# A change to a kernel

A Trainium2 kernel in raw Bass. Each change is traced through the code before it is run; then its result is given, and at the end why.

## The inputs

From the reference program:

~~~python
kernel_name = 'mk_xattn_seq_d1_seqx_r2_432b35'
~~~

The reference program's inputs, by name, type and shape:

~~~text
x: float32 [16, 256, 512]
ctx_1024: float32 [16, 256, 512]
fside_BxSx2_0: float32 [16, 256, 2]
fside_BxS2x2_0: float32 [16, 256, 2]
mask_BxS2_bf1: bool [16, 256]
L0_xattn_q_norm_g: float32 [512]
L0_xattn_q_norm_b: float32 [512]
L0_xattn_kv_norm_g: float32 [512]
L0_xattn_kv_norm_b: float32 [512]
L0_xattn_in_proj_w: float32 [1536, 512]
L0_xattn_in_proj_b: float32 [1536]
L0_xattn_out_proj_w: float32 [512, 512]
L0_xattn_out_proj_b: float32 [512]
L0_xattn_spatial_scale: float32 [16]
L0_xattn_spatial_offset: float32 [16]
L0_xattn_mlp_norm_g: float32 [512]
L0_xattn_mlp_norm_b: float32 [512]
L0_xattn_mlp_w1: float32 [2048, 512]
L0_xattn_mlp_b1: float32 [2048]
L0_xattn_mlp_w2: float32 [512, 2048]
L0_xattn_mlp_b2: float32 [512]
~~~

## The kernel

This version passes the check below. Parts that the changes do not touch are left out, as marked.

~~~python
import itertools
from contextlib import ExitStack
import concourse.bass as bass
from concourse import mybir
F32 = mybir.dt.float32
F16 = mybir.dt.float16
U8 = mybir.dt.uint8
ALU = mybir.AluOpType
ACT = mybir.ActivationFunctionType
AX = mybir.AxisListType
P = 128
LN_EPS = 1e-05
# ... lines 13 to 23 left out
    def wait_ge(self, sem, value):
        if value > self.reached.get(id(sem), 0):
            self.reached[id(sem)] = value
            self.engine.wait_ge(sem, value)
def due(slot, first, every, count):
    k, rest = divmod(slot - first, every)
    return (k,) if rest == 0 and 0 <= k < count else ()
def build_block(nc, x, ctx, tok_xy, q_xy, mask, w_qkv, w_o, w_1, w_2, cols, b_o, b_2, sp_scale, sp_offset, out, w2_dram):
    B, L, D = x.shape
    T = ctx.shape[1]
    H = sp_scale.shape[1]
    HD = D // H
    FF = w_1.shape[1]
    KT = D // P
# ... lines 38 to 44 left out
    assert (B, L, T, D, HD, KT, HG, MT) == (16, 256, 256, 512, 32, 4, 4, 16)
    es = ExitStack()
    with es:
        ARENA, ARENA_END = 16512, 229344
        at, top = {}, [ARENA]
        def sb(name, shape, dt, off=None):
            size = mybir.dt.size(dt)
            for n in shape[1:]:
                size *= n
            if off is None:
                off = top[0]
                top[0] += (size + 31) // 32 * 32
                assert top[0] <= ARENA_END, (name, top[0])
            at[name] = off
            return nc.alloc_sbuf_tensor_at(name, shape, dt, offset=off)
# ... lines 60 to 82 left out
        inv = sb("inv", [P, 13], F32)
        gain = sb("gain", [P, 3, KT], F32)
        gain_1 = sb("gain_1", [P, 4, KT], F32)
        b_scale = sb("b_scale", [P, 2], F32)
        factor = sb("factor", [P, 5], F32)
        up_scale = sb("up_scale", [P, 4], F32)
        w_2_scale = sb("w_2_scale", [P, 4], F32)
        hid_norm = sb("hid_norm", [P, 2, 4], F32)
        hid_scale = sb("hid_scale", [P, 4], F32)
        one = sb("one", [P, 1], F32)
        bias_qkv = sb("bias_qkv", [P, 3 * KT], F32)
        bias_1 = sb("bias_1", [P, MT], F32)
        b_o_sb = sb("b_o", [P, D], F32)
        b_2_sb = sb("b_2", [P, D], F32)
        w_sec = [sb(f"w_{n}", [P, 2, KT, D], F16) for n in "qkvo"]
        w_1_sb = sb("w_1", [P, 2, KT, FF], F16)
        w_2_sb = sb("w_2", [P, W2_RING, 2, D], F16)
        raw = sb("raw", [P, 4, D], F32)
        x1_n = sb("x1_n", [P, D], F32)
        x_nat = sb("x_nat", [P, 2, 2, D], F16)
        xT = sb("xT", [P, XT_RING, 2, 2 * KT, P], F16)
        qk_parts = sb("qk_parts", [P, 3, 2, L], F16)
        stack = sb("stack", [P, STACK_RING, HPG, 2, L], F16)
        soft = sb("soft", [P, SOFT_RING, LC, T], F32)
        p_nat = sb("p_nat", [P, NAT_RING, 2, LC, T], F16)
        pT = sb("pT", [P, PT_RING, 2 * LC * TC, P], F16)
        v_parts = sb("v_parts", [P, 2, TC, 2, D], F16)
        dist = sb("dist", [P, DIST_RING, LC, T], F32)
        tok_rows = sb("tok_rows", [P, 2, T], F32)
        attnT = sb("attnT", [P, 2, 2, HG, L], F16)
        x1 = sb("x1", [P, X1_RING, D], F32)
        h_nat = sb("h_nat", [P, 2, 2, D], F16)
        hT = sb("hT", [P, 2, 2, 2 * KT, P], F16)
        u = sb("u", [P, U_RING, CH, L], F32)
        hid = sb("hid", [P, HID_RING, CH, 2, L], F16)
        w_stage = [sb(f"w_stage{i}", [P, KT, D], F32, at["w_1"] + i * KT * D * 4) for i in range(4)]
        c_stage = [sb(f"c_stage{i}", [P, KT, D], F32, off) for i, off in enumerate((at["u"], at["hid"], at["hT"]))]
        square_out = sb("square_out", [P, KT * D], F32, at["x1"])
# ... lines 121 to 127 stand in the diff
        cols_sq = sb("cols_sq", [P, cols.shape[1]], F32, at["x1"] + (KT + 1) * D * 4 + T)
        mask_row = sb("mask_row", [B, T], F16, at["x1"] + (KT + 1) * D * 4 + 2 * T)
        def bank(name):
            return es.enter_context(nc.psum_tensor(name, [P, 512], F32))
        ps_s = bank("ps_s")
        ps_pv = bank("ps_pv")
        ps_qk = bank("ps_qk")
        ps_vo = bank("ps_vo")
        ps_up = [bank("ps_up0"), bank("ps_up1")]
        ps_down = [bank("ps_down0"), bank("ps_down1")]
        def sem(name):
            return es.enter_context(nc.semaphore(name))
        def sems(name, count):
            return [sem(f"{name}{i}") for i in range(count)]
        DMA = 16
        G_Q, B_Q, G_KV, B_KV, B_IN, G_M, B_M, B_1 = 0, 4, 8, 12, 16, 28, 32, 36
        SEC_Q, SEC_K, SEC_V, SEC_O = range(4)
        ITEM, GROUP, BATCH = 1, HPG, H
        W1, W2 = range(2)
        N_CHUNKS = MT // CH
        FIRST = 32
        def by_scalar(i):
            return i < FIRST and i % 2 == 1
        def n_phi(i):
            return i + 1 - min(i + 1, FIRST) // 2
        UP = 31
        DOWN = UP + 6
        N_STEPS = B * MT
        FIRST_SLOT, LAST_SLOT = -32, DOWN + N_STEPS + 4
        s_cols, s_small, s_bo, s_b2, s_mask, s_id = [sem(n) for n in ("s_cols", "s_small", "s_bo", "s_b2", "s_mask", "s_id")]
        s_raw, s_st, s_ag, s_ve, s_rs, s_ap = sems("s_raw", 4), sem("s_st"), sem("s_ag"), sem("s_ve"), sem("s_rs"), sem("s_ap")
        s_xhi, s_xlo, s_xt = sem("s_xhi"), sem("s_xlo"), sems("s_xt", 4)
        s_qk, s_qkhi, s_qklo, s_stack = sem("s_qk"), sem("s_qkhi"), sem("s_qklo"), sems("s_stack", STACK_RING)
        s_v, s_vhi, s_vlo = sem("s_v"), sem("s_vhi"), sem("s_vlo")
        s_xy, s_sq, s_d2, s_dist, s_mrow = sem("s_xy"), sem("s_sq"), sem("s_d2"), sem("s_dist"), sem("s_mrow")
        s_bias, s_score, s_max, s_exp, s_one, s_inv, s_phi, s_plo = [
            sem(n) for n in ("s_bias", "s_score", "s_max", "s_exp", "s_one", "s_inv", "s_phi", "s_plo")]
# ... lines 165 to 176 left out
        s_mkept, s_tv, s_brow, s_bcol, s_brow_o, s_bo_all = sem("s_mkept"), sem("s_tv"), sem("s_brow"), sem("s_bcol"), sem("s_brow_o"), sem("s_bo_all")
        s_row, s_rowd, s_rowd_1 = sem("s_row"), sems("s_rowd", 3), sem("s_rowd_1")
        ID_ONES, ID_HALF, ID_FILL, ID_STACK = 1, 3, 4, 5
        AT = {SEC_K: 0, SEC_Q: 1, SEC_V: 2, SEC_O: 3}
# ... lines 181 to 209 left out
        for slot in range(FIRST_SLOT, LAST_SLOT):
# ... lines 211 to 222 left out
        ps_bias = {SEC_K: ps_down[0], SEC_Q: ps_down[1], SEC_V: ps_down[0]}
# ... lines 224 to 231 left out
        def at_tile(slot, steady, *early):
            for b, slots in enumerate(early):
                yield from ((b, n) for n in range(4) if slot == slots[n])
            for n in range(4):
                for b in due(slot, steady[n] + BATCH * len(early), BATCH, B - len(early)):
                    yield b + len(early), n
# ... lines 238 to 254 left out
        def qk_bias(G, which):
            sec = SEC_Q if which else SEC_K
            return bias_qkv[:, sec * KT + G % HG:sec * KT + G % HG + 1]
        def w_src(sec):
            src = w_o if sec == SEC_O else w_qkv[:, sec * D:(sec + 1) * D]
            return src.rearrange("(k p) n -> p k n", p=P)
        def c_src(n, k):
            if n < N_CHUNKS:
                return w_1[k * P:(k + 1) * P, n * D:(n + 1) * D]
# ... lines 264 to 271 left out
        def sync_program(engine):
# ... lines 273 to 297 left out
            def bias_turn(sec):
                gate.wait_ge(s_row, AT[sec] + 1)
                e.dma_start(bias_qkv[:, sec * KT:(sec + 1) * KT], (row_q if sec == SEC_Q else row_kv)[:]).then_inc(s_rowd[sec], DMA)
# ... lines 301 to 315 left out
            def h_turn(b, tt):
# ... lines 317 to 319 left out
                e.dma_start_transpose(hT[:, b % 2, tt, :, :], h_nat[:, tt, :, :].rearrange("p w d -> p (w d)")).then_inc(s_ht[tt], DMA)
            def load_residual(t):
# ... lines 322 to 327 left out
                e.dma_start(x1[:, ring, :], x_rows[t]).then_inc(s_res[ring], DMA)
# ... lines 329 to 333 left out
            def store_out(t):
                gate.wait_ge(s_out, t + 1)
                e.dma_start(out_rows[t], x1[:, t % X1_RING, :]).then_inc(s_store[t % X1_RING], DMA)
            def load_weight(sec):
                e.dma_start(w_stage[sec][:], w_src(sec)).then_inc(s_w[sec - SEC_V], DMA)
            def load_quarters(sec):
                for k in range(KT):
                    e.dma_start(w_stage[sec][:, k, :], w_src(sec)[:, k, :]).then_inc((s_wk if sec == SEC_K else s_wq)[k], DMA)
            def load_chunk(n, k):
                if n >= C_STAGES:
                    gate.wait_ge(s_wlo, n_piece(n - C_STAGES, k))
                    gate.wait_ge(s_brow, 3 + min(n - C_STAGES + 1, N_CHUNKS))
                e.dma_start(staged(n, k), c_src(n, k)).then_inc(s_wc[n % C_STAGES][k], DMA)
            def store_w2(s):
                gate.wait_ge(s_wlo, n_piece(N_CHUNKS, s))
                e.dma_start(w2_dram[s], w2_stage(s)).then_inc(s_w2st[s % W2_RING], DMA)
            def load_small():
                e.dma_start(scale_neg[:], sp_scale.to_broadcast([P, H])).then_inc(s_small, DMA)
                e.dma_start(offset_sb[:], sp_offset.to_broadcast([P, H])).then_inc(s_small, DMA)
                e.dma_start(q_neg[:], q_xy).then_inc(s_small, DMA)
            def load_mask():
                e.dma_start(mask_u8[:], mask).then_inc(s_mask, DMA)
            def load_out_bias():
                e.dma_start(b_o_sb[:], b_o.to_broadcast([P, D])).then_inc(s_bo, DMA)
            def load_mlp_bias():
                e.dma_start(b_2_sb[:], b_2.to_broadcast([P, D])).then_inc(s_b2, DMA)
            for slot in range(FIRST_SLOT, LAST_SLOT + 1):
                if slot == -32:
                    e.dma_start(cols_sb[:], cols).then_inc(s_cols, DMA)
                for sec, at_slot in ((SEC_K, -31), (SEC_Q, -29)):
                    if slot == at_slot:
                        load_quarters(sec)
                for sec, at_slot in ((SEC_V, -25), (SEC_O, -14)):
                    if slot == at_slot:
                        load_weight(sec)
                if slot == -28:
                    load_small()
                    load_mask()
                    load_coordinates(0)
                if slot == 0:
# ... lines 374 to 385 stand in the diff
                for i in due(slot, 4, ITEM, N_ITEMS):
                    p_turn(i)
                for b, n in at_tile(slot, (-18, -17, -9, -8), (-27, -26, -20, -19), (5, 6, 8, 9), (14, 15, 23, 24)):
                    x_turn(b, n)
                for tt in range(LC):
                    for b in due(slot, H_APPLY[tt] + 2, BATCH, B):
                        h_turn(b, tt)
                for s in due(slot, 20, ITEM, MT):
                    store_w2(s)
                for s in due(slot, DOWN - 2, ITEM, N_STEPS):
                    load_w2(s)
                for b, n in at_tile(slot, (-33, -32, -21, -20), (-32, -32, -30, -30), (-2, -1, 2, 3), (6, 7, 11, 12)):
                    load_tile(b, n)
                for b in after_first(slot, -4, 1):
                    load_coordinates(b)
                for tt in range(LC):
                    for b in due(slot, 18 + tt, BATCH, B):
                        load_residual(2 * b + tt)
                    for b in due(slot, DOWN + MT + 2 + tt, BATCH, B):
                        store_out(2 * b + tt)
                for step in due(slot, -6, ITEM, 2 * N_CHUNKS * KT):
                    load_chunk(*divmod(step, KT))
            for ring in range(X1_RING):
                last = (N_TILES - 1 - ring) // X1_RING
                e.wait_ge(s_store[ring], DMA * (last + 1))
        def tensor_program(engine):
            e, gate = engine, Gate(engine)
            def weight_bias(sec):
                gate.wait_ge(s_cols, DMA)
                b_ln = B_Q if sec == SEC_Q else B_KV
                if sec == SEC_V:
                    gate.wait_ge(s_row, ROW_K)
                for k in range(KT):
                    if sec == SEC_V:
                        gate.wait_ge(s_w[0], DMA)
                    else:
                        gate.wait_ge((s_wk if sec == SEC_K else s_wq)[k], DMA)
                    mm = e.matmul(ps_bias[sec][0:1, :], cols_sb[:, b_ln + k:b_ln + k + 1], w_stage[sec][:, k, :],
# ... lines 424 to 441 left out
            def total(w):
# ... lines 443 to 445 left out
                if w in (AT[SEC_V], AT[SEC_O]):
# ... lines 447 to 458 left out
            def qk_project():
                for G in range(N_HG):
                    b, hg = divmod(G, HG)
                    for which, sec in ((0, SEC_K), (1, SEC_Q)):
# ... lines 463 to 474 left out
            def vo_project():
                for use in vo_uses:
                    kind, b, tt = use
                    if kind == "v":
                        gate.wait_ge(s_xt[tt], DMA * (b + 1))
                        gate.wait_ge(s_wlo, AT[SEC_V] + 1)
# ... lines 481 to 484 left out
                    for k in range(KT):
                        for xp, wp in PASSES:
                            first, last = (k, xp, wp) == (0, 0, 0), (k, xp, wp) == (KT - 1,) + PASSES[-1]
                            if kind == "v":
                                mm = e.matmul(ps_vo[:], xT_of(b, 0)[:, tt, xp * KT + k, :],
                                              w_sec[SEC_V][:, wp, k, :], start=first, stop=last)
# ... lines 491 to 521 left out
                    gate.wait_ge(s_ht[tt], DMA * (b + 1))
                gate.wait_ge(s_wlo, n_piece(N_CHUNKS - 1, KT - 1))
                gate.wait_ge(s_u, s - 1)
                gate.wait_ge(s_n2, N_W)
                gate.wait_ge(s_bcol, BIAS_1)
                for k in range(KT):
                    for wp, xp in PASSES:
                        mm = e.matmul(ps_up[s % 2][:, 0:L], w_1_sb[:, wp, k, m * P:(m + 1) * P], hT[:, b % 2, :, xp * KT + k, :],
                                      start=(k, wp, xp) == (0, 0, 0), stop=(k, wp, xp) == (KT - 1,) + PASSES[-1])
                mm.then_inc(s_m1)
            def mlp_down(s):
                b, m = divmod(s, MT)
                chunk, i = divmod(s, CH)
                gate.wait_ge(s_hidlo, chunk + 1)
                gate.wait_ge(s_w2[s % W2_RING], DMA * (s // W2_RING + 1))
                gate.wait_ge(s_bo_all, 1)
                gate.wait_ge(s_wh, 2 * N_CHUNKS * KT)
                for tt in range(LC):
                    if m == 0:
                        gate.wait_ge(s_out, 2 * (b - 1) + tt + 1)
                    for hp, wp in PASSES:
                        mm = e.matmul(ps_down[tt][:], hid[:, chunk % HID_RING, i, hp, tt * P:(tt + 1) * P], w_2_sb[:, s % W2_RING, wp, :],
                                      start=(m == 0 and (hp, wp) == PASSES[0]), stop=(m == MT - 1 and (hp, wp) == PASSES[-1]))
                mm.then_inc(s_m2)
            def clear_rows():
                e.matmul(ps_bias_1[:], w_sec[SEC_K][:, HI, 0, 0:P], w_sec[SEC_K][:, HI, 0, :], start=True, stop=True)
            def warm(count):
                gate.wait_ge(s_id, ID_FILL)
                for _ in range(count):
                    e.matmul(ps_pv[:], fill[:, 0, 0:P], fill, start=True, stop=True)
            def keep_busy(bank, count):
                if bank is ps_down[0]:
                    gate.wait_ge(s_bo_all, 1)
                gate.wait_ge(s_wlo, AT[SEC_K] + 1)
                for _ in range(count):
                    e.matmul(bank[:], w_sec[SEC_K][:, HI, 0, 0:P], w_sec[SEC_K][:, HI, 0, :], start=True, stop=True)
            STEPS = KT * len(PASSES)
            SLOT_STEPS = 14
# ... lines 560 to 573 stand in the diff
                    clear_rows()
                if slot == 4:
                    value_bias_out()
                for s in due(slot, UP, ITEM, N_STEPS):
                    mlp_up(s)
                for which in range(2):
                    for G in due(slot, QK_PROJ + 2 * which, GROUP, N_HG):
                        for _ in range(STEPS):
                            next(qk)
                for w in range(N_W):
                    if slot == TOTAL[w]:
                        total(w)
                for step in due(slot, 1, ITEM, MT):
                    w1_bias(*divmod(step, CH))
                for tt in range(2):
                    vo_ready += STEPS * len(due(slot, V_PROJ[tt], BATCH, B))
                    vo_ready += STEPS * len(due(slot, O_PROJ[tt], BATCH, B))
                vo_done = min(VO_FILL, vo_ready)
                for _ in range(vo_done):
                    next(vo)
                vo_ready -= vo_done
                for G in due(slot, 9, GROUP, N_HG):
                    attend(G)
                for i in due(slot, UP, ITEM, N_ITEMS - 1 - UP):
                    scores(UP + 1 + i)
                if 0 <= slot < DOWN:
                    taken = 1 + (3 if due(slot, 9, GROUP, N_HG) else 0) + (6 if slot % 2 else 0) + (6 if slot >= UP else 0)
                    taken += vo_done + (4 if due(slot, 1, ITEM, MT) else 0)
                    taken += 16 if slot == 4 else 0
                    keep_busy(ps_pv if slot < 9 else ps_down[0], max(0, SLOT_STEPS - taken))
                for s in due(slot, DOWN, ITEM, N_STEPS):
                    mlp_down(s)
        def scalar_program(engine):
            e, gate = engine, Gate(engine)
            def columns_square():
                gate.wait_ge(s_cols, DMA)
                e.activation(cols_sq[:], cols_sb[:], ACT.Square).then_inc(s_colsq)
            def quarter_squares(sec):
                for k in range(KT):
                    gate.wait_ge((s_wk if sec == SEC_K else s_wq)[k], DMA)
                    gate.wait_ge(s_wsq, KT * AT[sec] - KT + k + 1)
                    e.activation(square_out[:, k * D:(k + 1) * D], w_stage[sec][:, k, :], ACT.Square,
                                 accum_out=w_ssq[:, AT[sec], k:k + 1]).then_inc(s_wsq)
            def weight_square(sec):
                w = AT[sec]
                gate.wait_ge(s_w[sec - SEC_V], DMA)
                gate.wait_ge(s_wsq, WSQ[w - 1])
                e.activation(square_out[:], w_stage[sec][:].rearrange("p k n -> p (k n)"), ACT.Square,
                             accum_out=sums[:, of_tensor(w)]).then_inc(s_wsq)
            def chunk_square(n, k):
                gate.wait_ge(s_wc[n % C_STAGES][k], n_staged(n))
                gate.wait_ge(s_row, ROW_Q)
                gate.wait_ge(s_wh, KT * n + k)
                e.activation(ps_down[1][:], staged(n, k), ACT.Square, accum_out=ssq[:, KT * n + k:KT * n + k + 1]).then_inc(s_wh)
            def by_column(row):
                return row.rearrange("p (q m) -> p m q", m=KT)
            def bias_row(sec):
                gate.wait_ge(s_brow, AT[sec] + 1)
                if sec == SEC_V:
                    gate.wait_ge(s_rowd[SEC_K], DMA)
# ... lines 634 to 639 stand in the diff
            def weight_hi(sec, pieces):
                gate.wait_ge(s_gs, GAINED_Q if sec == SEC_Q else GS[AT[sec]])
                for k in pieces:
                    scale = factor[:, 2:3] if sec == SEC_O else gain[:, sec, k:k + 1]
                    e.activation(w_sec[sec][:, HI, k, :], w_stage[sec][:, k, :], ACT.Copy, scale=scale).then_inc(s_whi)
            def w1_hi(c, k):
                gate.wait_ge(s_gs, GS[AT_W1 + c])
                gate.wait_ge(s_wlo, 2)
                gate.wait_ge(s_brow, 2)
                e.activation(w_1_sb[:, HI, k, c * D:(c + 1) * D], staged(c, k), ACT.Copy, scale=gain_1[:, c, k:k + 1]).then_inc(s_whi)
            def w2_hi(s):
                c, m = divmod(s, CH)
                gate.wait_ge(s_gs, GS[AT_W2 + c])
                gate.wait_ge(s_w2st[s % W2_RING], DMA * (s // W2_RING))
                e.activation(w_2_sb[:, s % W2_RING, HI, :], staged(N_CHUNKS + c, m), ACT.Copy, scale=w_2_scale[:, c:c + 1]).then_inc(s_whi)
            def v_hi(b, tt):
                gate.wait_ge(s_v, n_half(b, tt))
                gate.wait_ge(s_pv, 4 * (b - 2) + 4)
                e.activation(v_parts[:, b % 2, tt, HI, :], ps_vo[:], ACT.Copy).then_inc(s_vhi)
            def qk_hi(G, which):
                gate.wait_ge(s_qk, n_qk(G, which))
                if G:
                    gate.wait_ge(s_stack[(G - 1) % STACK_RING], n_stack(G - 1))
                gate.wait_ge(s_bcol, BIAS_Q if which else BIAS_K)
                src, hi, _ = qk_of(which)
                twice = src.rearrange("p (o l) -> p o l", o=1).to_broadcast([P, 2, L])
                e.activation(hi, twice, ACT.Identity, bias=qk_bias(G, which)).then_inc(s_qkhi)
            def exps(i):
                ring = i % SOFT_RING
                gate.wait_ge(s_one, (i - SOFT_RING) // 2 + 1)
                for lc in range(LC):
                    gate.wait_ge(s_max, 2 * i + lc + 1)
                    e.activation(soft[:, ring, lc, :], soft[:, ring, lc, :], ACT.Exp, scale=-1.0, bias=neg_max[:, ring, lc:lc + 1],
                                 accum_out=row_sum[:, ring, lc:lc + 1]).then_inc(s_exp)
            def p_hi_odd(i):
                nat, ring = i % NAT_RING, i % SOFT_RING
                gate.wait_ge(s_pnorm, i // 2 + 1)
                if i >= NAT_RING:
                    gate.wait_ge(s_pt[(i - NAT_RING) % PT_RING], n_pt(i - NAT_RING))
                e.activation(p_nat[:, nat, HI, :, :], soft[:, ring, :, :], ACT.Copy).then_inc(s_phi_odd)
            def attn_hi(G):
                b, hg = divmod(G, HG)
                gate.wait_ge(s_pv, G + 1)
                gate.wait_ge(s_o, n_half(b - 2, 1))
                e.activation(attnT[:, b % 2, HI, hg, :], ps_pv[:, 0:L], ACT.Copy, scale=1.0 / P_SCALE).then_inc(s_ahi)
            def dist_square(b, c):
                gate.wait_ge(s_xy, DMA * (b + 1))
                gate.wait_ge(s_cst, 1)
# ... lines 688 to 694 stand in the diff
                    e.activation(dst, tok_rows[:, c, :], ACT.Square, bias=q_neg[:, col:col + 1]).then_inc(s_sq)
            def dist_sqrt(b):
                gate.wait_ge(s_d2, b + 1)
                d = dist[:, b % DIST_RING, :, :]
                e.activation(d, d, ACT.Sqrt).then_inc(s_dist)
            def up_out(s):
                chunk, i = divmod(s, CH)
                gate.wait_ge(s_m1, s + 1)
                gate.wait_ge(s_hidlo, chunk - U_RING + 1)
                gate.wait_ge(s_gs, GS[AT_W1 + 3])
                gate.wait_ge(s_bcol, BIAS_1)
                gate.wait_ge(s_wlo, n_piece(2 * N_CHUNKS - 2, KT - 1))
                e.activation(u[:, chunk % U_RING, i, :], ps_up[s % 2][:, 0:L], ACT.Identity, scale=up_scale[:, chunk % N_CHUNKS:chunk % N_CHUNKS + 1],
                             bias=bias_1[:, s % MT:s % MT + 1]).then_inc(s_u)
            def mlp_gelu(chunk):
                gate.wait_ge(s_u, CH * (chunk + 1))
                tile = u[:, chunk % U_RING, :, :]
                e.activation(tile, tile, ACT.Gelu).then_inc(s_gelu)
            for slot in range(FIRST_SLOT, LAST_SLOT + 1):
                if slot == -32:
                    columns_square()
                for which in range(2):
                    for G in due(slot, QK_PROJ + 2 * which + 1, GROUP, N_HG):
                        qk_hi(G, which)
                for G in due(slot, 10, GROUP, N_HG):
                    if slot >= UP:
                        attn_hi(G)
                for i in due(slot, 3, ITEM, N_ITEMS):
                    if by_scalar(i):
                        p_hi_odd(i)
                for i in due(slot, 0, ITEM, N_ITEMS):
                    exps(i)
                for G in due(slot, 10, GROUP, N_HG):
                    if slot < UP:
                        attn_hi(G)
                for s in due(slot, UP, ITEM, N_STEPS):
                    up_out(s)
# ... lines 732 to 738 stand in the diff
                    bias_rows_1()
                for sec, at_slot in ((SEC_K, -25), (SEC_Q, -20), (SEC_V, -3)):
                    if slot == at_slot:
                        weight_hi(sec, range(KT))
                for half_of in due(slot, 1, ITEM, 2):
                    weight_hi(SEC_O, range(2 * half_of, 2 * half_of + 2))
                for sec, at_slot in ((SEC_K, -31), (SEC_Q, -30)):
                    if slot == at_slot:
                        quarter_squares(sec)
                for sec, at_slot in ((SEC_V, -6), (SEC_O, -2)):
                    if slot == at_slot:
                        weight_square(sec)
                for c in range(2):
                    if slot == -22:
                        dist_square(0, c)
                    for b in after_first(slot, -1 + c, 7 + c):
                        dist_square(b, c)
                for step in due(slot, -4, ITEM, 2 * N_CHUNKS * KT):
                    chunk_square(*divmod(step, KT))
                for step in due(slot, 2, ITEM, MT):
                    w1_hi(*divmod(step, KT))
                for s in due(slot, 18, ITEM, MT):
                    w2_hi(s)
                for chunk in due(slot, UP + CH - 1, CH, B * N_CHUNKS):
                    mlp_gelu(chunk)
                if slot == -4:
                    dist_sqrt(0)
                for b in after_first(slot, 2, 10):
                    dist_sqrt(b)
        def vector_program(engine):
            e, gate = engine, Gate(engine)
            def column_sums():
                gate.wait_ge(s_colsq, 1)
                e.tensor_reduce(sums[:, 0:13], cols_sq[:].rearrange("p (s k) -> p s k", k=KT), AX.X, ALU.add).then_inc(s_colsum)
            def mix_columns():
                gate.wait_ge(s_tot, 1)
                for n, (g, shift) in enumerate(((2, 3), (0, 1), (7, 8))):
                    e.scalar_tensor_tensor(out=mix[:, n:n + 1], in0=ps_tot[:, shift:shift + 1], scalar=1.0 / D, in1=sums[:, g:g + 1],
                                           op0=ALU.mult, op1=ALU.add).then_inc(s_mix)
                e.tensor_scalar(bias_d[:], ps_tot[:, 4:13], 1.0 / D, None, ALU.mult).then_inc(s_mix)
            def square_norm(w):
                gate.wait_ge(s_tot, w + 2)
                mine, square = norm2[:, w:w + 1], ps_tot[:, of_tensor(w)]
                if w in MIX:
                    bias = {AT[s]: s for s in (SEC_K, SEC_Q, SEC_V)}.get(w, 5 + w - AT_W1)
# ... lines 784 to 787 left out
            def gains(w):
# ... lines 789 to 792 left out
                if w < AT[SEC_O]:
                    sec = {AT[s]: s for s in (SEC_K, SEC_Q, SEC_V)}[w]
                    g = G_Q if sec == SEC_Q else G_KV
                    e.tensor_scalar(gain[:, sec, :], cols_sb[:, g:g + KT], my_inv, W_SCALE, ALU.mult, ALU.mult).then_inc(s_gs)
                    if sec != SEC_V:
                        e.tensor_scalar(b_scale[:, sec:sec + 1], my_inv, A_SCALE, None, ALU.mult).then_inc(s_gs)
                elif w == AT[SEC_O]:
                    e.tensor_scalar(factor[:, 2:3], my_inv, W_SCALE_WIDE, None, ALU.mult).then_inc(s_gs)
                    e.scalar_tensor_tensor(out=factor[:, 3:4], in0=mine, scalar=1.0 / (A_SCALE * W_SCALE_WIDE),
                                           in1=norm[:, AT[SEC_V]:AT[SEC_V] + 1], op0=ALU.mult, op1=ALU.mult).then_inc(s_gs)
# ... lines 803 to 810 left out
            def score_factors():
                key, query = slice(AT[SEC_K], AT[SEC_K] + 1), slice(AT[SEC_Q], AT[SEC_Q] + 1)
# ... lines 813 to 833 left out
            def small_scale():
                gate.wait_ge(s_gs, GS[AT[SEC_Q]])
                e.tensor_scalar(scale_neg[:], scale_neg[:], factor[:, 1:2], -1.0, ALU.mult, ALU.mult).then_inc(s_cst)
                e.tensor_scalar(offset_sb[:], offset_sb[:], factor[:, 1:2], None, ALU.mult).then_inc(s_cst)
            def bias_column(sec):
                part = slice(sec * KT, (sec + 1) * KT)
                gate.wait_ge(s_rowd[sec], DMA)
                e.tensor_tensor(bias_qkv[:, part], bias_qkv[:, part], cols_sb[:, B_IN + sec * KT:B_IN + (sec + 1) * KT], ALU.add).then_inc(s_bcol)
                gate.wait_ge(s_bcol, 2 * AT[sec] + 1)
                gate.wait_ge(s_gs, GAINED_Q if sec == SEC_Q else GS[AT[sec]])
                e.tensor_scalar(bias_qkv[:, part], bias_qkv[:, part], b_scale[:, sec:sec + 1], None, ALU.mult).then_inc(s_bcol)
            def bias_v_spread():
                gate.wait_ge(s_rowd[SEC_V], DMA)
                gate.wait_ge(s_wsq, WSQ[3])
                part = slice(SEC_V * KT, (SEC_V + 1) * KT)
                e.tensor_tensor(bias_qkv[:, part], bias_qkv[:, part], cols_sb[:, B_IN + SEC_V * KT:B_IN + (SEC_V + 1) * KT],
# ... lines 850 to 867 left out
            def w1_lo(c, k):
# ... lines 869 to 872 left out
                e.scalar_tensor_tensor(out=w_1_sb[:, LO, k, c * D:(c + 1) * D], in0=staged(c, k), scalar=gain_1[:, c, k:k + 1],
                                       in1=w_1_sb[:, HI, k, c * D:(c + 1) * D], op0=ALU.mult, op1=ALU.subtract).then_inc(s_wlo)
# ... lines 875 to 879 left out
            def masks():
                gate.wait_ge(s_mask, DMA)
                e.tensor_scalar(mask_f32[:], mask_u8[:], 0.0, -3.0e38, ALU.is_equal, ALU.mult).then_inc(s_mrow)
                gate.wait_ge(s_mrow, 1)
                e.tensor_scalar(mask_row[:], mask_f32[:], 3.0e38, None, ALU.mult).then_inc(s_mrow)
# ... lines 885 to 899 left out
            def h_lo(b, tt):
                gate.wait_ge(s_hhi, n_half(b, tt))
                e.tensor_tensor(h_nat[:, tt, LO, :], x1_n[:], h_nat[:, tt, HI, :], ALU.subtract).then_inc(s_hlo)
# ... lines 903 to 910 left out
            def score_max(i):
# ... lines 912 to 915 left out
                gate.wait_ge(s_gs, GS[AT[SEC_Q]])
# ... lines 917 to 943 left out
            def add_residual(b, tt):
                t = 2 * b + tt
                tile = x1[:, t % X1_RING, :]
# ... lines 947 to 950 left out
            def h_stats(b, tt):
# ... lines 952 to 954 left out
                e.bn_stats(stats[:, 4 + tt, :], x1[:, t % X1_RING, :]).then_inc(s_hst)
                gate.wait_ge(s_hst, t + 1)
                gate.wait_ge(s_hap, t - 1)
                e.bn_aggr(mean_var[:, 4 + tt, :], stats[:, 4 + tt, :]).then_inc(s_hag)
                gate.wait_ge(s_hag, t + 1)
                gate.wait_ge(s_hrs, t - 1)
                e.tensor_scalar(var_eps[:, 4 + tt:5 + tt], mean_var[:, 4 + tt, 1:2], LN_EPS, H_SCALE ** -2, ALU.add, ALU.mult).then_inc(s_hve)
            def hid_lo(chunk):
                gate.wait_ge(s_hidhi, chunk + 1)
                e.scalar_tensor_tensor(out=hid[:, chunk % HID_RING, :, LO, :], in0=u[:, chunk % U_RING, :, :], scalar=hid_scale[:, chunk % N_CHUNKS:chunk % N_CHUNKS + 1],
                                       in1=hid[:, chunk % HID_RING, :, HI, :], op0=ALU.mult, op1=ALU.subtract).then_inc(s_hidlo)
            def mlp_out(t):
                tile = x1[:, t % X1_RING, :]
                gate.wait_ge(s_m2, MT * (t // 2 + 1))
                gate.wait_ge(s_xb2, t + 1)
                e.scalar_tensor_tensor(out=tile, in0=ps_down[t % 2][:], scalar=factor[:, 4:5], in1=tile, op0=ALU.mult, op1=ALU.add).then_inc(s_out)
            for slot in range(FIRST_SLOT, LAST_SLOT + 1):
                if slot == -31:
                    column_sums()
                for i in due(slot, 0, ITEM, N_ITEMS):
                    score_max(i)
                for k in due(slot, 2, 2, N_ITEMS // 2):
                    inverse(k)
                for b, n in at_tile(slot, (-30, -29, -17, -17), (-30, -30, -28, -28), (1, 2, 4, 4), (9, 10, 15, 15)):
                    norm_stats(b, n)
                    norm_aggregate(b, n)
                for b, which in at_pair(slot, (-29, -17), (-30, -28), (2, 4), (10, 15)):
                    norm_eps(b, which)
                if slot == -30:
                    mix_columns()
                for w in range(N_W):
                    if slot == NORM[w]:
                        square_norm(w)
                    if slot == GAIN[w]:
                        gains(w)
                if slot == 31:
                    hidden_norm()
                if slot == 33:
# ... lines 993 to 1003 stand in the diff
                if slot == 5:
                    bias_out()
                if slot == 21:
                    bias1_columns()
                for tt in range(LC):
                    for b in due(slot, O_PROJ[tt] + 2, BATCH, B):
                        add_residual(b, tt)
                        h_stats(b, tt)
                    for b in due(slot, DOWN + MT, BATCH, B):
                        mlp_out(2 * b + tt)
                for i in due(slot, 3, ITEM, N_ITEMS):
                    if not by_scalar(i):
                        p_lo(i)
                for which in range(2):
                    for G in due(slot, QK_PROJ + 2 * which + 1, GROUP, N_HG):
                        qk_lo(G, which)
                if slot == -4:
                    small_scale()
                for G in due(slot, 10, GROUP, N_HG):
                    if slot >= UP:
                        attn_lo(G)
                for chunk in due(slot, UP + CH + 1, CH, B * N_CHUNKS):
                    hid_lo(chunk)
                for sec, pieces, at_slot in ((SEC_K, range(1), -26), (SEC_K, range(1, KT), -25), (SEC_Q, range(KT), -20),
                                            (SEC_V, range(KT), -3)):
                    if slot == at_slot:
# ... lines 1030 to 1036 stand in the diff
                        h_lo(b, tt)
                    for b in due(slot, V_PROJ[tt] + 2, BATCH, B):
                        v_lo(b, tt)
                for step in due(slot, 3, ITEM, MT):
                    w1_lo(*divmod(step, KT))
                for s in due(slot, 19, ITEM, MT):
                    w2_lo(s)
                for i in due(slot, 3, ITEM, N_ITEMS):
                    if by_scalar(i):
                        p_lo(i)
                for G in due(slot, 10, GROUP, N_HG):
                    if slot < UP:
                        attn_lo(G)
        def gpsimd_program(engine):
            e, gate = engine, Gate(engine)
            def norm_root(w):
                gate.wait_ge(s_n2, w + 1 if w < N_W else N_W + 4)
                gate.wait_ge(s_id, ID_HALF)
                e.tensor_tensor(norm[:, w:w + 1], norm2[:, w:w + 1], half[:, 0, 0:1], ALU.pow).then_inc(s_pow)
            def norm_rstd(b, which):
                gate.wait_ge(s_ve, n_pair(b, which))
                gate.wait_ge(s_id, ID_HALF)
                gate.wait_ge(s_ap, n_tile(b - 1, 2 * which + 1))
                e.tensor_tensor(rstd[:, pair(which)], var_eps[:, pair(which)], half[:, 1, 0:2], ALU.pow).then_inc(s_rs)
            def h_rstd(b, tt):
                t = 2 * b + tt
                gate.wait_ge(s_hve, t + 1)
                gate.wait_ge(s_hap, t - 1)
                e.tensor_tensor(rstd[:, 4 + tt:5 + tt], var_eps[:, 4 + tt:5 + tt], half[:, 1, 0:1], ALU.pow).then_inc(s_hrs)
            def norm_apply(b, n):
                gate.wait_ge(s_rs, n_pair(b, n // 2))
                e.tensor_scalar(shift[:, n:n + 1], mean_var[:, n, 0:1], rstd[:, n:n + 1], -1.0, ALU.mult, ALU.mult).then_inc(s_sh)
                gate.wait_ge(s_sh, n_tile(b, n))
                e.tensor_scalar(raw[:, n, :], raw[:, n, :], rstd[:, n:n + 1], shift[:, n:n + 1], ALU.mult, ALU.add).then_inc(s_ap)
            def h_apply(b, tt):
                t = 2 * b + tt
                gate.wait_ge(s_hrs, t + 1)
                gate.wait_ge(s_hlo, t)
# ... lines 1075 to 1077 left out
                e.tensor_scalar(x1_n[:], x1[:, t % X1_RING, :], rstd[:, 4 + tt:5 + tt], shift[:, 4 + tt:5 + tt], ALU.mult, ALU.add).then_inc(s_hap)
# ... lines 1079 to 1085 left out
            def h_hi(b, tt):
                gate.wait_ge(s_hap, n_half(b, tt))
                gate.wait_ge(s_ht[tt], DMA * b)
                e.tensor_scalar(h_nat[:, tt, HI, :], x1_n[:], 1.0, 1.0, ALU.mult, ALU.mult).then_inc(s_hhi)
# ... lines 1090 to 1106 left out
                mine.then_inc(s_phi)
            def bias_tile(i):
                b, h = divmod(i, H)
                gate.wait_ge(s_dist, b + 1)
                gate.wait_ge(s_plo, i - SOFT_RING + 1)
                gate.wait_ge(s_cst, 3)
                e.tensor_scalar(soft[:, i % SOFT_RING, :, :], dist[:, b % DIST_RING, :, :], scale_neg[:, h:h + 1], offset_sb[:, h:h + 1],
                                ALU.mult, ALU.add).then_inc(s_bias)
            def hid_hi(chunk):
                gate.wait_ge(s_gelu, chunk + 1)
                gate.wait_ge(s_m2, CH * (chunk - HID_RING + 1))
                gate.wait_ge(s_gs, GS_ALL)
                gate.wait_ge(s_wlo, n_piece(2 * N_CHUNKS - 1, KT - 1))
                e.tensor_scalar(hid[:, chunk % HID_RING, :, HI, :], u[:, chunk % U_RING, :, :], hid_scale[:, chunk % N_CHUNKS:chunk % N_CHUNKS + 1], 1.0,
                                ALU.mult, ALU.mult).then_inc(s_hidhi)
            def add_b_o(t):
                tile = x1[:, t % X1_RING, :]
                gate.wait_ge(s_res[t % X1_RING], DMA * (t // X1_RING + 1))
                gate.wait_ge(s_bo_all, 1)
                e.tensor_tensor(tile, tile, b_o_sb[:], ALU.add).then_inc(s_xbo)
            def add_b_2(t):
                tile = x1[:, t % X1_RING, :]
                gate.wait_ge(s_hap, t + 1)
                gate.wait_ge(s_b2, DMA)
                e.tensor_tensor(tile, tile, b_2_sb[:], ALU.add).then_inc(s_xb2)
            e.memset(one[:], 1.0).then_inc(s_id)
            e.memset(half[:, 0, :], 0.5).then_inc(s_id)
            e.memset(half[:, 1, :], -0.5).then_inc(s_id)
            gate.wait_ge(s_id, ID_HALF)
            e.memset(fill, 1.0).then_inc(s_id)
            gate.wait_ge(s_id, ID_FILL)
            e.memset(stack[96:97, :, :, 0, :], 1.0).then_inc(s_id)
            gate.wait_ge(s_id, ID_STACK)
            for slot in range(FIRST_SLOT, LAST_SLOT + 1):
                for w in range(AT_W1):
                    if slot == NORM[w]:
                        norm_root(w)
                if slot == 32:
# ... lines 1145 to 1153 stand in the diff
                        h_hi(b, tt)
                for i in due(slot, -2, ITEM, N_ITEMS):
                    bias_tile(i)
                for i in due(slot, 2, ITEM, N_ITEMS):
                    if by_scalar(i):
                        p_normalise(i)
                    else:
                        p_hi(i)
                for w in range(AT_W1, N_W):
                    if slot == NORM[w]:
                        norm_root(w)
                if slot == -22:
                    dist_sum(0)
                for b in after_first(slot, 1, 9):
                    dist_sum(b)
                for chunk in due(slot, UP + CH, CH, B * N_CHUNKS):
                    hid_hi(chunk)
                for tt in range(LC):
                    for b in due(slot, (20, 23)[tt], BATCH, B):
                        add_b_o(2 * b + tt)
                    for b in due(slot, (29, 40)[tt], BATCH, B):
                        add_b_2(2 * b + tt)
                    for b in due(slot, H_APPLY[tt], BATCH, B):
                        h_rstd(b, tt)
                        h_apply(b, tt)
        block = es.enter_context(nc.Block())
        block.sync(sync_program)
        block.scalar(scalar_program)
        block.vector(vector_program)
        block.gpsimd(gpsimd_program)
        block.tensor(tensor_program)
def kernel(**inputs):
    import numpy as np
    import concourse.bacc as bacc
    from concourse.bass_utils import run_bass_kernel_spmd
    a = {k.replace("L0_xattn_", ""): np.asarray(v) for k, v in inputs.items()}
    x = a["x"]
    B, L, D = x.shape
# ... lines 1192 to 1216 left out
    x1 = nc.dram_tensor("x1_scratch", (B * L // P, P, D), F32).ap()
    build_block(nc, *aps, out, x1)
    return run_bass_kernel_spmd(nc, [arrays], core_ids=[0]).results[0]["out_0"]
~~~

## The check

Each version is built for the chip and then run in the instruction-level simulator with its race detector on. The run must end, and the outputs must be finite and agree with the reference within bounds. A version can fail by a data race, a semaphore race, a deadlock, NaN or inf, wrong values, a read of memory that it has not written, or a refusal by the build. The simulator fills memory that was never written with NaN and refuses most reads of bytes that still belong to an earlier tile.

## Change 1, to the kernel above

~~~diff
--- before.py
+++ after.py
@@ -121,7 +121,7 @@
         mask_f32 = sb("mask_f32", [B, T], F32, at["x1"] + (KT + 1) * D * 4 + 4 * T)
         sq = sb("sq", [P, LC, T], F32, at["x1_n"])
         row_kv = sb("row_kv", [1, D], F32, at["x1"] + KT * D * 4)
-        row_q = sb("row_q", [1, D], F32, at["x1_n"])
+        row_q = sb("row_q", [1, D], F32, at["x1"] + (KT + 1) * D * 4)
         rows_1 = sb("rows_1", [P, D], F32, at["x1"] + (KT + 1) * D * 4)
         bias_v = sb("bias_v", [P, KT, P], F32, at["x1"] + KT * D * 4)
         mask_u8 = sb("mask_u8", [B, T], U8, at["x1"] + (KT + 1) * D * 4)
@@ -374,12 +374,12 @@
                     load_out_bias()
                 if slot == 6:
                     load_mlp_bias()
-                for sec, at_slot in ((SEC_K, -25), (SEC_Q, -24), (SEC_V, -1)):
+                for sec, at_slot in ((SEC_K, -25), (SEC_Q, -24), (SEC_V, 0)):
                     if slot == at_slot:
                         bias_turn(sec)
                 if slot == 18:
                     bias_turn_1()
-                if slot == -4:
+                if slot == -25:
                     keep_mask()
                 for G in due(slot, QK_PROJ + 4, GROUP, N_HG):
                     stack_copies(G)
@@ -560,14 +560,14 @@
             VO_FILL = 6
             qk, vo, vo_ready = qk_project(), vo_project(), 0
             for slot in range(FIRST_SLOT, LAST_SLOT + 1):
-                for at_slot, count in ((-32, 10), (-30, 1), (-28, 1), (-8, 12), (-6, 6)):
+                for at_slot, count in ((-32, 10), (-30, 1), (-28, 1), (-8, 12), (-6, 8)):
                     if slot == at_slot:
                         warm(count)
                 if slot == -32:
                     column_totals()
                 if -1 <= slot < UP:
                     scores(slot + 1)
-                for sec, at_slot in ((SEC_K, -31), (SEC_Q, -29), (SEC_V, -3)):
+                for sec, at_slot in ((SEC_K, -31), (SEC_Q, -29), (SEC_V, -2)):
                     if slot == at_slot:
                         weight_bias(sec)
                 if slot == 0:
@@ -634,6 +634,7 @@
                 e.activation(by_column((row_q if sec == SEC_Q else row_kv)[:]), ps_bias[sec][0:1, :].rearrange("p (m q) -> p m q", m=KT), ACT.Copy).then_inc(s_row)
             def bias_rows_1():
                 gate.wait_ge(s_brow, 3 + N_CHUNKS)
+                gate.wait_ge(s_rowd[SEC_Q], DMA)
                 gate.wait_ge(s_mkept, DMA)
                 gate.wait_ge(s_colsum, 1)
                 e.activation(by_column(rows_1[0:97, :]), ps_bias_1[0:97, :].rearrange("p (m q) -> p m q", m=KT), ACT.Copy).then_inc(s_row)
@@ -688,7 +689,6 @@
                 gate.wait_ge(s_bias, H * (b - DIST_RING + 1))
                 gate.wait_ge(s_d2, b)
                 gate.wait_ge(s_hlo, 2 * (b - 2))
-                gate.wait_ge(s_rowd[SEC_Q], DMA)
                 for lc in range(LC):
                     dst = (dist[:, b % DIST_RING, lc, :], sq[:, lc, :])[c]
                     col = (b * LC + lc) * 2 + c
@@ -732,7 +732,7 @@
                 for tt in range(TC):
                     for b in due(slot, V_PROJ[tt] + 2, BATCH, B):
                         v_hi(b, tt)
-                for sec, at_slot in ((SEC_K, -26), (SEC_Q, -24), (SEC_V, -2)):
+                for sec, at_slot in ((SEC_K, -26), (SEC_Q, -24), (SEC_V, -1)):
                     if slot == at_slot:
                         bias_row(sec)
                 if slot == 17:
@@ -993,11 +993,11 @@
                     hidden_scales()
                 if slot == -26:
                     small_negate()
+                    masks()
                 if slot == -21:
                     bias_column(SEC_K)
                 if slot == -5:
                     bias_column(SEC_Q)
-                    masks()
                     score_factors()
                 if slot == 3:
                     bias_v_spread()
@@ -1030,7 +1030,7 @@
                         weight_lo(sec, pieces)
                 for half_of in due(slot, 1, ITEM, 2):
                     weight_lo(SEC_O, range(2 * half_of, 2 * half_of + 2))
-                for b, n in at_tile(slot, (-19, -18, -10, -9), (-30, -28, -25, -24), (4, 5, 7, 8), (13, 14, 22, 23)):
+                for b, n in at_tile(slot, (-19, -18, -10, -9), (-30, -28, -26, -24), (4, 5, 7, 8), (13, 14, 22, 23)):
                     x_lo(b, n)
                 for tt in range(LC):
                     for b in due(slot, H_APPLY[tt] + 1, BATCH, B):
@@ -1145,9 +1145,9 @@
                     norm_root(N_W)
                 for b, which in at_pair(slot, (-28, -16), (-30, -28), (3, 5), (11, 16)):
                     norm_rstd(b, which)
-                for b, n in at_tile(slot, (-27, -24, -16, -15), (-30, -29, -28, -25), (3, 4, 5, 6), (11, 12, 16, 17)):
+                for b, n in at_tile(slot, (-27, -24, -16, -15), (-30, -29, -28, -26), (3, 4, 5, 6), (11, 12, 16, 17)):
                     norm_apply(b, n)
-                for b, n in at_tile(slot, (-20, -19, -11, -10), (-30, -29, -28, -25), (3, 4, 6, 7), (12, 13, 21, 22)):
+                for b, n in at_tile(slot, (-20, -19, -11, -10), (-30, -29, -28, -26), (3, 4, 6, 7), (12, 13, 21, 22)):
                     x_hi(b, n)
                 for tt in range(LC):
                     for b in due(slot, H_APPLY[tt] + 1, BATCH, B):
~~~

### Trace

1. The diff, hunk by hunk.
 - `row_q` ([1, D] F32) moves from `at["x1_n"]` to `at["x1"] + (KT + 1) * D * 4`.
 - Sync: `bias_turn(SEC_V)` moves from slot -1 to 0, and `keep_mask()` from -4 to -25.
 - Tensor: the `warm` count at -6 goes from 6 to 8 (`ps_pv`); `weight_bias(SEC_V)` moves from -3 to -2 (`ps_down[0]`).
 - Scalar: `bias_rows_1` gains a wait on `s_rowd[SEC_Q]`, and `dist_square` loses it; `bias_row(SEC_V)` moves from -2 to -1.
 - Vector: `masks()` moves from -5 to -26; `x_lo` of batch 0, tile 2 moves from -25 to -26.
 - GpSimd: `norm_apply` and `x_hi` of batch 0, tile 3 move from -25 to -26.

2. The new bytes of `row_q`. Let R = `at["x1"]` + 5*512*4 = `at["x1"]` + 10240. `row_q` is 512*4 = 2048 bytes on partition 0, so it covers R+0 to R+2048. With T = 256 the other tenants are:
 - `mask_u8` [16, 256] U8 at R+0 to R+256;
 - `cols_sq` starting at R+256;
 - `mask_row` [16, 256] F16 at R+512 to R+1024;
 - `mask_f32` [16, 256] F32 at R+1024 to R+2048;
 - `rows_1` at R+0 to R+2048.

 All of them include partition 0. `row_q` therefore overwrites the batch 0 row of all three mask buffers. The old place, `x1_n`, was shared with `sq`.

3. `sq` against the removed wait. `dist_square(0, 1)` at slot -22 writes `sq` at `x1_n`. With `row_q` gone from there, the removed `gate.wait_ge(s_rowd[SEC_Q], DMA)` guarded nothing that remains in those bytes. That removal is sound.

4. `rows_1` against `row_q`. Scalar writes `rows_1` at slot 17, and the DMA of `bias_turn(SEC_Q)` reads `row_q`. The added `gate.wait_ge(s_rowd[SEC_Q], DMA)` waits for the full 16, which is completion. This pair is ordered.

5. `cols_sq` against `row_q`. Vector's `column_sums` at -31 reads `cols_sq`. Scalar reaches `bias_row(SEC_Q)` only after `weight_hi(SEC_K)` at -25, which waits on `s_gs` from Vector's `gains`. How `s_colsum` feeds that chain (`column_totals`, `gains`) lies in left-out lines, so this pair is left open; the verdict need not rest on it.

6. Does the writer of `row_q` wait for the mask buffers to be finished? Scalar, slot -24, runs `bias_row(SEC_Q)`. Its body is fully printed up to the activation:
 `gate.wait_ge(s_brow, AT[sec] + 1)`, which is `s_brow` >= 2;
 `if sec == SEC_V: gate.wait_ge(s_rowd[SEC_K], DMA)`, skipped for Q;
 then the activation into `by_column(row_q[:])`, `.then_inc(s_row)`.
 There is no wait on `s_mask`, `s_mrow` or `s_mkept`. The only printed wait on `s_mkept` is in `bias_rows_1`, at slot 17.

7. Who touches the mask bytes, and when?
 - Sync at -28: `e.dma_start(mask_u8[:], mask).then_inc(s_mask, DMA)` writes R+0 to R+256.
 - Vector at -26: `masks()` waits `s_mask` 16, reads `mask_u8`, writes `mask_f32`, waits `s_mrow` 1, reads `mask_f32`, writes `mask_row`, and brings `s_mrow` to 2.
 - Sync at -25: `keep_mask()`. Its body is left out, but it is the step whose end `s_mkept` marks, and the `rows_1` write waits for exactly that because it overlays `mask_row`.

 Slots are positions in each engine's own program, not times. The Trainium skill's architecture page says the engines run in parallel and synchronize only through semaphores. Slot -24 on Scalar is not after slot -26 on Vector unless a semaphore says so.

8. Is there an indirect order through `s_brow`? Its second increment comes from Tensor's `weight_bias(SEC_Q)` at -29. The printed waits there are `s_cols` 16 and each `s_wq[k]` 16, all from loads. Increments and further lines of that function are left out, but nothing printed on Tensor waits on a mask semaphore, and a bias matmul has no use for the mask.

9. Is there an indirect order through Scalar's earlier work?
 - `columns_square` at -32 waits `s_cols`.
 - `quarter_squares` at -31 and -30 wait `s_wk`/`s_wq` and `s_wsq`.
 - `bias_row(SEC_K)` at -26 waits `s_brow` 1.
 - `weight_hi(SEC_K)` at -25 waits `s_gs` >= `GS[AT[SEC_K]]`.

 Only the last waits directly on Vector. Could those `gains` come after `masks()`? Vector runs `weight_lo` for K piece 0 at -26. The `w1_lo` form suggests that it subtracts the HI part, so it needs `weight_hi(SEC_K)` first. Hence `gains` for K must be issued at slot -26 or earlier. Within slot -26 the order is the `for w` loop with `gains(w)`, then `small_negate()`, then `masks()`. So the `s_gs` increments Scalar needs come from instructions ahead of `masks()`, and reaching them says nothing about `masks()`.

10. Does sync order help? Sync issues `keep_mask` at -25 and `bias_turn(SEC_Q)` at -24, which waits `s_row` 2. That makes the `row_q` reader follow on the queue, not the `row_q` writer. Scalar waits on no semaphore that sync raises after `keep_mask` before its slot -24 write. Even an issued `keep_mask` would not have finished reading: the DMA page of the Trainium skill makes the full completion count the only sign.

11. Follow it to the failure. Scalar's ACTIVATE writes R+0 to R+2048 on partition 0. Vector's two mask instructions read and write the same bytes with nothing between, and so does the outgoing `mask_row` transfer. In the other direction, a late `masks()` would overwrite `row_q` before `bias_turn(SEC_Q)` copies it to `bias_qkv`. Either way two engines touch one range unordered. In the version before, `row_q` lay in `x1_n` and the pair did not exist.

12. The remaining places.
 - V bias: Tensor at -2, Scalar at -1 waiting `s_brow` 3 and `s_rowd[SEC_K]`, sync at 0 waiting `s_row` 3. Vector's `bias_v_spread` at 3 waits `s_rowd[SEC_V]`, and this chain has no cycle.
 - The extra `warm` matmuls write `ps_pv` at -6 on the same in-order engine, before attention.
 - `norm_apply(0, 3)` at -26 waits `s_rs`, from GpSimd slot -28; `x_lo(0, 2)` at -26 follows an `x_hi` at -28. No loop appears in the printed lines.
 - `masks()` earlier on Vector waits only on the -28 load, which sync issues without waiting on Vector in the printed lines.

13. Weighing. The new `row_q` write over the mask bytes has no wait behind it on any path printed, and the missing edge holds on every schedule for the race detector. Wrong mask or bias values would only be a consequence. The forecast is a data race between Scalar's `row_q` write and the mask work in the same bytes: Vector's `masks()` or the `keep_mask` transfer.

Verdict before the run: it fails with a data race (chance of passing: 7 in 100).

### Result

The version failed with a data race.

~~~text
RaceCondition: Single-core race (core 0)
WRITE(row_q_119) without proper synchronization with prior op READ(mask_u8_122) which is DVE instruction #23, but this WRITE is only synchronized with DVE instructions through #21.
Prior Instruction I-5073 : DVE TensorScalarPtr wait:S[s_mask]>=16 out=[dt.float32@mask_f32_116_set:[[256, 16], [1, 256]]] in=[dt.uint8@mask_u8_122_set:[[256, 16], [1, 256]], 0, -300000000000000000000000000000000000000] op0=AluOpType.is_equal reverse0=False op1=AluOpType.mult reverse1=False apply_transpose=False is_tensor_scalar_addr=False is_scalar_tensor_tensor=False is_tensor_tensor_scan=False negate_second_output=False  update:S[s_mrow]++1
Current Instruction I-2283 : ACT Activation wait:S[s_brow]>=2 out=[dt.float32@row_q_119_set:[[512, 1], [1, 4], [4, 128]]] in=[dt.float32@ps_down1_set:[[512, 1], [1, 512]], 0, 1, 0] func=ActivationFunctionType.Copy  update:S[s_row]++1
~~~

## Trying a fix

Step 6 found it: ACT's row_q_119 write waits only for s_brow>=2, synchronized with DVE through #21, while masks() reads mask_u8_122 in #23. Waiting on s_mkept also covers the outgoing mask_row copy, which s_mrow alone would leave racing.

~~~diff
--- before.py
+++ after.py
@@ -630,4 +630,6 @@
             def bias_row(sec):
                 gate.wait_ge(s_brow, AT[sec] + 1)
+                if sec == SEC_Q:
+                    gate.wait_ge(s_mkept, DMA)
                 if sec == SEC_V:
                     gate.wait_ge(s_rowd[SEC_K], DMA)
~~~

The full count of `s_mkept` follows the mask copy, which likely waits for both `masks()` instructions, so every mask access precedes the `row_q` write. `keep_mask()` sits behind `bias_turn(SEC_K)`, fed by Scalar slot -26, and `masks()` needs nothing visible from Scalar slot -24, so a deadlock is unlikely. The left-out body of `keep_mask()` and a fault hidden by this one, perhaps around the later V bias, are the remaining risks; passing is likely. Chance of passing: 80 in 100.

The patched version passed the check.

The run confirms that the wait on `s_mkept` closes the race without a deadlock; the patched version was not run on a chip. It cures the fault and keeps every line of the change. That the count covers both `masks()` instructions and the `mask_row` copy is a guess at the left-out `keep_mask`. Scalar's work behind `bias_row(SEC_Q)` gives up its overlap with them. No hunk was tested alone.

## Why change 1 failed

The rule is the message's: a write must be synchronized with the earlier read of those bytes. In the original kernel `row_q` lay in `x1_n`, away from the mask, so the pair needed no wait.

A chip would be exposed too: the Trainium skill's architecture page calls unsynced concurrent access to the same memory a real hazard. Which bytes would be lost there is not run.

The trace in hindsight. The forecast was right. Step 6 decided it, and steps 7 to 10 rule out indirect orders.

Step 2's list of tenants is incomplete: those bytes also lie in the ring `x1` or, if that ring has five slots or fewer, run into the buffers allocated after it; `X1_RING` stands in left-out lines, and the race does not turn on it.

Step 12 is false in "waits only on the -28 load": `masks()` also waits for `s_mrow` >= 1, its own increment, as step 7 had written; harmless.

Step 9 inferred the place of `gains` from the left-out `weight_lo`; the message is consistent with it, though it does not name the last synchronized instruction. Step 7 relied on the left-out `keep_mask`; the message names the `mask_u8` read, so a race with that transfer is not shown. Step 5's doubt about `cols_sq` is likely settled, since that Vector read comes early among the instructions already synchronized. Step 3's removed wait is still absent in the patched version, which passed.

To carry over. When a scratch buffer is moved onto another offset, list every tenant of those bytes and check that the new write is ordered, directly or through other engines, after the last read or write of each earlier tenant, and each later tenant's first write after the last use of the moved buffer; slot numbers in separate engine programs give no order.
